# A change to a kernel

A Trainium2 kernel in Tile. Each change is traced through the code before it is run; then its result is given, and at the end why.

## The inputs

From the reference program:

~~~python
kernel_name = 'mk_sandwich_d1_jaxref_r8_2bfc5d'
~~~

The reference program's inputs, by name, type and shape:

~~~text
L0_attn_x: float32 [8, 512, 128]
L0_attn_wq: float32 [1, 128, 128]
L0_attn_wk: float32 [1, 128, 128]
L0_attn_wv: float32 [1, 128, 128]
L0_attn_wo: float32 [1, 128, 128]
L0_ffn_g1: float32 [128]
L0_ffn_g2: float32 [128]
L0_ffn_w_down: float32 [128, 64]
L0_ffn_wq: float32 [64, 64]
L0_ffn_wk: float32 [64, 64]
L0_ffn_wv: float32 [64, 64]
L0_ffn_w_up: float32 [64, 128]
L0_ffn_router_w: float32 [128, 8]
L0_ffn_w1: float32 [8, 128, 256]
L0_ffn_w2: float32 [8, 256, 128]
L0_ffn_w3: float32 [8, 128, 256]
~~~

## The kernel

This version passes the check below. Parts that the changes do not touch are left out, as marked.

~~~python
from contextlib import ExitStack
import concourse.bass as bass
import concourse.tile as tile
from concourse import mybir
from concourse.masks import make_identity
from concourse._compat import with_exitstack
F32 = mybir.dt.float32
BF16 = mybir.dt.bfloat16
I32 = mybir.dt.int32
AF = mybir.ActivationFunctionType
ALU = mybir.AluOpType
AX = mybir.AxisListType
P = 128
EPS = 1e-5
NEG = -1e30
NEG_BF = -(2.0**100)
@with_exitstack
def kernel_body(
    ctx: ExitStack,
    tc: tile.TileContext,
    x: bass.AP,
    a_wq: bass.AP,
    a_wk: bass.AP,
    a_wv: bass.AP,
    a_wo: bass.AP,
    g1: bass.AP,
    g2: bass.AP,
    w_down: bass.AP,
    f_wq: bass.AP,
    f_wk: bass.AP,
    f_wv: bass.AP,
    w_up: bass.AP,
    router_w: bass.AP,
    w1: bass.AP,
    w2: bass.AP,
    w3: bass.AP,
    rope_a: bass.AP,
    rope_f: bass.AP,
    out: bass.AP,
):
    nc = tc.nc
    B, T, D = x.shape
    NT = T // P
# ... lines 44 to 50 stand in the diff
    GT = GB * NT
    const = ctx.enter_context(tc.tile_pool(name="const", bufs=1))
    keep = ctx.enter_context(tc.tile_pool(name="keep", bufs=1))
# ... lines 54 to 59 stand in the diff
            psum[name] = stack.enter_context(
                tc.tile_pool(name=f"ps_{name}_{n}", bufs=n, space=bass.MemoryType.PSUM)
            )
    def wide(name):
        return psum["wide"].tile([P, 2, 512], F32, tag="wide", name=name)
    def bank(name):
        return psum["bank"].tile([P, 512], F32, tag="bank", name=name)
    x_all = keep.tile([P, B * NT, D], F32, name="x_all")
    for b in range(B):
        nc.sync.dma_start(
            out=x_all[:, b * NT : (b + 1) * NT, :],
            in_=x[b].rearrange("(t p) d -> p t d", p=P),
        )
    wqk = const.tile([P, 2, 2, D], F32, name="wqk")
    for i, w in enumerate((a_wq, a_wk)):
        nc.scalar.dma_start(out=wqk[:, i, 0, :], in_=w[0])
        nc.scalar.dma_start(out=wqk[:, i, 1, 0 : D // 2], in_=w[0][:, D // 2 : D])
        nc.scalar.dma_start(out=wqk[:, i, 1, D // 2 : D], in_=w[0][:, 0 : D // 2])
    ropea = const.tile([P, 2, T], F32, name="ropea")
    nc.scalar.dma_start(out=ropea, in_=rope_a)
    wv = const.tile([P, D], F32, name="wv")
    nc.scalar.dma_start(out=wv, in_=a_wv[0])
    wo = const.tile([P, D], F32, name="wo")
    nc.scalar.dma_start(out=wo, in_=a_wo[0])
    wdown = const.tile([P, L], F32, name="wdown")
    nc.gpsimd.dma_start(out=wdown, in_=w_down)
    wqkv = const.tile([L, 3, L], F32, name="wqkv")
    for i, w in enumerate((f_wq, f_wk, f_wv)):
        nc.gpsimd.dma_start(out=wqkv[:, i, :], in_=w)
    wup = const.tile([L, D], F32, name="wup")
    nc.gpsimd.dma_start(out=wup, in_=w_up)
    wr = const.tile([P, E], F32, name="wr")
    nc.gpsimd.dma_start(out=wr, in_=router_w)
    g1c = const.tile([P, 1], F32, name="g1c")
    nc.gpsimd.dma_start(out=g1c, in_=g1.rearrange("(p o) -> p o", o=1))
    g2c = const.tile([P, 1], F32, name="g2c")
    nc.gpsimd.dma_start(out=g2c, in_=g2.rearrange("(p o) -> p o", o=1))
    ropef = const.tile([P, NT, 2, HD], F32, name="ropef")
    nc.gpsimd.dma_start(out=ropef, in_=rope_f.rearrange("(t p) s d -> p t s d", p=P))
    w1s = const.tile([P, E, F], F32, name="w1s")
    w3s = const.tile([P, E, F], F32, name="w3s")
    w2s = const.tile([P, E, FC, D], F32, name="w2s")
    for s in range(2):
        es = slice(s * E // 2, (s + 1) * E // 2)
        nc.sync.dma_start(out=w1s[:, es, :], in_=w1[es].rearrange("e d f -> d e f"))
        nc.sync.dma_start(out=w3s[:, es, :], in_=w3[es].rearrange("e d f -> d e f"))
        nc.sync.dma_start(
            out=w2s[:, es, :, :], in_=w2[es].rearrange("e (c f) d -> f e c d", f=P)
        )
    ident = const.tile([P, P], F32, name="ident")
# ... lines 110 to 148 stand in the diff
    half = const.tile([P, 2 * GT], F32, name="half")
    nc.gpsimd.memset(half, -0.5)
    def root(x, tag):
        n = x.shape[1]
        y = stat.tile([P, n], F32, tag=f"root_{tag}", name=f"root_{tag}")
        nc.gpsimd.tensor_tensor(y, x, half[:, :n], ALU.pow)
        return y
    def moments(src, n0, tag, n=NT):
        st = stat.tile([P, n, 6], F32, tag="bnst", name=f"bnst_{tag}_{n0}")
        mv = stat.tile([P, n, 2], F32, tag=f"mv_{tag}", name=f"mv_{tag}_{n0}")
        for i in range(n):
            nc.vector.bn_stats(st[:, i, :], src[:, n0 + i, :])
# ... lines 161 to 163 left out
    def ln_stats(src, n0, tag, n=NT):
        mv = moments(src, n0, tag, n)
        ve = stat.tile([P, n], F32, tag="ve", name=f"ve_{tag}_{n0}")
        nc.vector.tensor_scalar(ve, mv[:, :, 1], EPS, None, ALU.add)
        return mv, root(ve, tag)
    def ln_apply(dst, src, st, i):
        mv, rstd = st
        nc.vector.tensor_scalar(
            dst, src, mv[:, i, 0:1], rstd[:, i : i + 1], ALU.subtract, ALU.mult
        )
    def rms_stats(src, n0, tag, n=NT):
        ss = stat.tile([P, n], F32, tag="ss", name=f"ss_{tag}_{n0}")
        for i in range(n):
            sq = work.tile([P, D], F32, tag="sq", name=f"sq_{tag}_{n0}_{i}", bufs=1)
            nc.scalar.activation(
                sq, src[:, n0 + i, :], AF.Square, accum_out=ss[:, i : i + 1]
            )
        ve = stat.tile([P, n], F32, tag="ve", name=f"vr_{tag}_{n0}")
        nc.vector.tensor_scalar(ve, ss, 1.0 / D, EPS, ALU.mult, ALU.add)
        return root(ve, tag)
    def transposed(src, name, rows=P):
        ps = bank(name)
# ... lines 186 to 191 stand in the diff
        nc.gpsimd.tensor_scalar(d, d, -1.0, None, ALU.mult)
        return d
    x_stats, h_scale = {}, {}
    def stats_x(batches):
        st = ln_stats(x_all, batches[0] * NT, "x", len(batches) * NT)
        for i, b in enumerate(batches):
            x_stats[b] = st[0][:, i * NT : (i + 1) * NT, :], st[1][:, i * NT : (i + 1) * NT]
    class Wide:
        def __init__(self, b):
            self.b = b
            self.tiles = slice(b * NT, (b + 1) * NT)
            self.probs, self.roped = [], []
        def norm(self):
            b = self.b
            mv, rstd = x_stats.pop(b)
            shift = minus_product(mv[:, :, 0], rstd, "shift_x", f"shift_x_{b}")
            self.xn = work.tile([P, NT, D], F32, tag="xn", name=f"xn_{b}")
            for t in range(NT):
                nc.scalar.activation(
                    self.xn[:, t, :],
# ... lines 212 to 216 left out
        def turn(self):
            ps = transposed(self.xn, f"xnT_ps_{self.b}")
            self.xnT = work.tile([P, T], F32, tag="xnT", name=f"xnT_{self.b}")
            nc.scalar.copy(self.xnT, ps)
        def project(self, i):
            b = self.b
            pq = wide(f"pq_{b}_{i}")
            for s in range(2):
                nc.tensor.matmul(pq[:, s, :], wqk[:, i, s, :], self.xnT, start=True, stop=True)
            two = deep.tile([P, 2, T], F32, tag="pk", name=f"two_{b}_{i}", bufs=5)
            nc.vector.tensor_tensor(two, pq, ropea, ALU.mult)
            r = work.tile([P, T], F32, tag=f"roped{i}", name=f"roped_{b}_{i}", bufs=1)
            nc.gpsimd.tensor_tensor(r, two[:, 0, :], two[:, 1, :], ALU.add)
            self.roped.append(r)
        def values(self):
            pv = bank(f"pv_{self.b}")
            for t in range(NT):
# ... lines 234 to 240 stand in the diff
            self.v = work.tile([P, NT, D], F32, tag="v", name=f"v_{self.b}")
            nc.scalar.copy(self.v, pv.rearrange("p (t d) -> p t d", d=D))
        def scores(self, half):
            b = self.b
            q, k = self.roped
            if half == 0:
                self.sums = work.tile([P, NT], F32, tag="sums", name=f"sums_{b}")
            sc = wide(f"sc_{b}_{half}")
            for i in range(2):
                t = 2 * half + i
                n = (t + 1) * P
                nc.tensor.matmul(sc[:, i, :n], q[:, t * P : n], k[:, :n], start=True, stop=False)
                nc.tensor.matmul(sc[:, i, t * P : n], ident, mask_a, start=False, stop=True)
            for i in range(2):
                t = 2 * half + i
                n = (t + 1) * P
                nmax = deep.tile([P, 1], F32, tag="nmax", name=f"nmax_{b}_{t}")
                nc.vector.tensor_reduce(nmax, sc[:, i, :n], AX.X, ALU.max, negate=True)
                p = deep.tile([P, T], F32, tag="p", name=f"p_{b}_{t}")
                nc.scalar.activation(
                    p[:, :n],
                    sc[:, i, :n],
                    AF.Exp,
                    bias=nmax,
                    accum_out=self.sums[:, t : t + 1],
                )
# ... lines 267 to 312 stand in the diff
        def norm_result(self):
            self.r = ln_stats(h_all, self.b * NT, "r")
            self.shift = minus_product(
                self.r[0][:, :, 0], self.r[1], "shift_r", f"shift_r_{self.b}"
            )
        def add_result(self):
            n0 = self.b * NT
            for t in range(NT):
                nc.scalar.activation(
                    h_all[:, n0 + t, :],
                    h_all[:, n0 + t, :],
# ... lines 324 to 327 left out
        def add(self):
            nc.gpsimd.tensor_tensor(
                x_all[:, self.tiles, :], x_all[:, self.tiles, :], h_all[:, self.tiles, :], ALU.add
            )
        def norm_sum(self):
# ... lines 333 to 335 left out
            nc.vector.tensor_scalar(ve[:, :NT], mv[:, :, 1], EPS, None, ALU.add)
            nc.vector.tensor_scalar(ve[:, NT:], mv[:, :, 1], 1.0 + EPS, EPS**2, ALU.mult, ALU.add)
            kept = keep.tile([P, 2, 2 * NT], F32, name=f"h_scale_{b}")
            nc.gpsimd.tensor_tensor(kept[:, 0, :], ve, half[:, : 2 * NT], ALU.pow)
            for i in range(2):
                at = slice(i * NT, (i + 1) * NT)
                nc.gpsimd.tensor_tensor(kept[:, 1, at], mv[:, :, 0], kept[:, 0, at], ALU.mult)
            nc.gpsimd.tensor_scalar(kept[:, 1, :], kept[:, 1, :], -1.0, None, ALU.mult)
            h_scale[b] = kept
    def split(thirds, x, shape, tag, name, bufs):
        a, b, c = thirds
        nc.gpsimd.tensor_copy(a, x)
        r = work.tile(shape, F32, tag=tag, name=name, bufs=bufs)
        nc.gpsimd.tensor_tensor(r, x, a, ALU.subtract)
        yield
        nc.gpsimd.tensor_copy(b, r)
        nc.gpsimd.tensor_tensor(c, r, b, ALU.subtract)
    made = {}
    def scaled(dst, b, t, i):
        nc.gpsimd.tensor_scalar(
            dst,
            x_all[:, b * NT + t, :],
            h_scale[b][:, 0, i + t : i + t + 1],
            h_scale[b][:, 1, i + t : i + t + 1],
# ... lines 360 to 513 stand in the diff
            for j, pair in parts:
                n = T - j * P
                for i in range(2):
# ... lines 517 to 528 stand in the diff
                [P, 2, T], F32, tag="pk", name=f"pk_{self.name}_{parts[0][0]}_{parts[0][1]}", bufs=5
            )
            c = 0
# ... lines 532 to 551 stand in the diff
                    vpads[self.g][:, j, h, :],
                    self.p[j, h // 2][:, h % 2, :],
                    start=(self.g == 0 and j == 0),
# ... lines 555 to 564 stand in the diff
        pn8 = pn.rearrange("p (n d) -> p n d", d=2 * HD)
        rinv = work.tile([P, NT * H], F32, tag="frinv", name=f"frinv_{b}")
        nc.vector.reciprocal(rinv, pn8[:, :, HD])
        o_nat = work.tile([P, NT, L], F32, tag="o_nat", name=f"o_nat_{b}", bufs=1)
        nc.vector.tensor_tensor(
            o_nat.rearrange("p t (h d) -> p (t h) d", d=HD),
            pn8[:, :, 0:HD],
            rinv.unsqueeze(2).to_broadcast([P, NT * H, HD]),
            ALU.mult,
        )
# ... lines 575 to 583 stand in the diff
        for t in range(NT):
            nc.tensor.matmul(
                pu[:, t * P : (t + 1) * P], onT[:, t * P : (t + 1) * P], wup, start=True, stop=True
            )
        n = slice(b * NT, (b + 1) * NT)
        nc.vector.tensor_tensor(
            h_all[:, n, :], h_all[:, n, :], pu.rearrange("p (t d) -> p t d", d=D), ALU.add
        )
    def route(gr):
        n0 = gr * GT
        rs = rms_stats(h_all, n0, "t", GT)
        yield
        logits = work.tile([P, GT, E], F32, tag="logits", name=f"logits_{gr}")
        for bb in range(GB):
            b = gr * GB + bb
            ts = work.tile([P, NT, D], F32, tag="xn", name=f"ts_{b}")
            for t in range(NT):
                i = bb * NT + t
                nc.vector.tensor_scalar(
                    ts[:, t, :], h_all[:, n0 + i, :], rs[:, i : i + 1], None, ALU.mult
                )
            yield
            ps = transposed(ts, f"tT_ps_{b}")
            nc.scalar.activation(tT_all[:, b, :], ps, AF.Copy, scale=g2c)
            yield
            pl = bank(f"pl_{b}")
            for t in range(NT):
                nc.tensor.matmul(
                    pl[:, t * E : (t + 1) * E],
                    tT_all[:, b, t * P : (t + 1) * P],
                    wr,
                    start=True,
                    stop=True,
                )
            nc.vector.tensor_copy(
                logits[:, bb * NT : (bb + 1) * NT, :],
                pl[:, : NT * E].rearrange("p (t e) -> p t e", e=E),
            )
            yield
        def tmp(tag):
            return work.tile([P, GT, E], F32, tag=tag, name=f"{tag}_{gr}")
        def one(tag):
            return work.tile([P, GT], F32, tag=tag, name=f"{tag}_{gr}")
        def spread(a):
            return a.unsqueeze(2).to_broadcast([P, GT, E])
        orders = order.unsqueeze(1).to_broadcast([P, GT, E])
        tt, red = nc.vector.tensor_tensor, nc.vector.tensor_reduce
        top = one("top")
        red(top, logits, AX.X, ALU.max)
        tt(logits, logits, spread(top), ALU.subtract)
        probs = tmp("probs")
        nc.scalar.activation(probs, logits, AF.Exp)
        yield
        total = one("total")
        red(total, probs, AX.X, ALU.add)
        rtotal = one("rtotal")
        nc.vector.reciprocal(rtotal, total)
        tt(probs, probs, spread(rtotal), ALU.mult)
        def first_of_largest(src, n):
            m = one(f"m{n}")
            red(m, src, AX.X, ALU.max)
            eq = tmp("eq")
            tt(eq, src, spread(m), ALU.is_equal)
            tt(eq, eq, orders, ALU.mult)
# ... lines 648 to 652 left out
        yield
        m1, oh1 = first_of_largest(probs, 1)
        yield
        rest = tmp("rest")
        nc.vector.scalar_tensor_tensor(rest, oh1, -2.0, probs, ALU.mult, ALU.add)
        m2, oh2 = first_of_largest(rest, 2)
        yield
        tt(oh1, oh1, oh2, ALU.add)
        tt(oh1, oh1, probs, ALU.mult)
        tt(m1, m1, m2, ALU.add)
        rm = one("rm")
        nc.vector.reciprocal(rm, m1)
        tt(gate_all[:, n0 : n0 + GT, :], oh1, spread(rm), ALU.mult)
    def experts(b):
        def hidden(e):
            hid = deep.tile([P, FC, T], F32, tag="pk", name=f"hid_{b}_{e}", bufs=5)
            for c in range(FC):
                ph = wide(f"ph_{b}_{e}_{c}")
# ... lines 671 to 678 left out
                sil = deep.tile([P, T], F32, tag="p", name=f"sil_{b}_{e}_{c}")
                nc.scalar.activation(sil, ph[:, 0, :], AF.Silu)
                nc.vector.tensor_tensor(hid[:, c, :], sil, ph[:, 1, :], ALU.mult)
            return hid
        def collect(e, hid):
            py = bank(f"py_{b}_{e}")
# ... lines 685 to 693 left out
            for t in range(NT):
                n = b * NT + t
                nc.vector.scalar_tensor_tensor(
# ... lines 697 to 700 left out
                    ALU.mult,
                    ALU.add,
                )
        pending = None
        for e in range(E):
            hid = hidden(e)
            if pending is not None:
# ... lines 708 to 710 left out
    def finish(b):
        st = ln_stats(h_all, b * NT, "o", NT)
        y = work.tile([P, NT, D], F32, tag="xn", name=f"y_{b}")
        for t in range(NT):
            ln_apply(y[:, t, :], h_all[:, b * NT + t, :], st, t)
        nc.gpsimd.tensor_tensor(y, y, x_all[:, b * NT : (b + 1) * NT, :], ALU.add)
        nc.sync.dma_start(out=out[b].rearrange("(t p) d -> p t d", p=P), in_=y)
    side, later = [], []
    def step(tasks):
        while tasks:
            try:
                next(tasks[0])
                return True
            except StopIteration:
                tasks.pop(0)
    def aside():
        step(side) or step(later)
    N = B * NG
    units = [Unit(n) for n in range(N)]
# ... lines 730 to 812 stand in the diff
            w = batches[b - 2] if 0 <= b - 2 < B else None
            if nxt:
                nxt.norm()
            if w:
                w.norm_result()
            if u:
                u.project(0)
            if w:
                w.add_result()
            if v:
                v.turn_probs(0)
                v.turn_probs(1)
            if w:
# ... lines 826 to 831 stand in the diff
            if u:
# ... lines 833 to 873 stand in the diff
    for _ in route(1):
        pass
    for b in range(1, B):
        experts(b)
        finish(b - 1)
    finish(B - 1)
_INS = [
    "L0_attn_x",
    "L0_attn_wq",
    "L0_attn_wk",
    "L0_attn_wv",
# ... lines 885 to 898 left out
def _tables(length, width, head):
    import numpy as np
    f = np.float32
    pos = np.arange(length, dtype=f)
    half = width // 2
    freq = np.power(f(10000.0), -np.arange(half, dtype=f) / f(half)).astype(f)
    rad = (freq[:, None] * pos[None, :]).astype(f)
    cos, sin = np.cos(rad), np.sin(rad)
    mult = f(width ** (-0.5))
    rope_a = np.stack([np.concatenate([cos, cos]), np.concatenate([-sin, sin])], axis=1) * mult
    inv = (f(1.0) / np.power(f(10000.0), np.arange(0, head, 2, dtype=f) / f(head))).astype(f)
# ... lines 910 to 913 left out
    return np.ascontiguousarray(rope_a, dtype=f), np.ascontiguousarray(rope_f, dtype=f)
def kernel(**inputs):
# ... lines 916 to 918 left out
    from concourse import mybir as _mybir
    from concourse.bass_utils import run_bass_kernel_spmd as _run
    nc = _bacc.Bacc("TRN2", target_bir_lowering=False, num_devices=1)
    arrays, args = {}, []
    _, length, width = inputs["L0_attn_x"].shape
    rope_a, rope_f = _tables(length, width, inputs["L0_ffn_wq"].shape[0] // 16)
    given = [(name, inputs[name]) for name in _INS] + [("rope_a", rope_a), ("rope_f", rope_f)]
    for name, value in given:
        a = _np.ascontiguousarray(value)
        arrays[f"in_{name}_dram"] = a
        args.append(nc.dram_tensor(f"in_{name}_dram", a.shape, _mybir.dt.from_np(a.dtype), kind="ExternalInput").ap())
    for i, (shape, dtype) in enumerate(_OUTS):
        dt = _mybir.dt.from_np(_np.dtype(dtype))
        args.append(nc.dram_tensor(f"out_{i}_dram", shape, dt, kind="ExternalOutput").ap())
# ... lines 933 to 937 left out
~~~

## The check

Each version is built for the chip and then run in the instruction-level simulator with its race detector on. The run must end, and the outputs must be finite and agree with the reference within bounds. A version can fail by a data race, a semaphore race, a deadlock, NaN or inf, wrong values, a read of memory that it has not written, or a refusal by the build. The simulator fills memory that was never written with NaN and refuses most reads of bytes that still belong to an earlier tile. Tile gives a tile its slot at its first write; tiles of one tag take their slots in the order in which the code first writes them, while other ready work may be reordered; a deadlock over slots is found when the kernel is built. The race detector takes semaphore waits and drains, with what follows from them, as order. Queue order serves between TensorE's matmuls and transposes, except in the row-tile case below; on another engine it does not order a compute instruction's write after an earlier compute instruction's read, whatever the distance. It also counts as data races, when nothing orders them, two engines on one PSUM bank and 32-partition quadrant, reads included; two matmuls from different row tiles of one tiling mode into one bank and quadrant; and two Pool instructions in which different Q7 cores both read or both write the same 16 partitions, the cores being counted from each operand's start partition. A wait on an engine's compute instruction covers its earlier compute instructions. Most reads of SBUF or PSUM bytes last written under another tensor's name are refused, padding included.

## Change 1, to the kernel above

~~~diff
--- before.py
+++ after.py
@@ -44,7 +44,7 @@
     L = w_down.shape[1]
     H, HD, HP = 16, 4, 32
     NG = H // 4
-    HR, S9 = 64, 9 * HD
+    HR, S3, S9 = P // 2, 3 * HD, 9 * HD
     E, _, F = w1.shape
     FC = F // P
     GB = B // 2
@@ -54,6 +54,7 @@
     work = ctx.enter_context(tc.tile_pool(name="work", bufs=2))
     deep = ctx.enter_context(tc.tile_pool(name="deep", bufs=4))
     stat = ctx.enter_context(tc.tile_pool(name="stat", bufs=2))
+    dram = ctx.enter_context(tc.tile_pool(name="dram", bufs=1, space=bass.MemoryType.DRAM))
     psum = {}
     def banks(stack, **bufs):
         for name, n in bufs.items():
@@ -110,39 +111,51 @@
     make_identity(nc, ident)
     ident_bf = const.tile([P, P], BF16, name="ident_bf")
     nc.vector.tensor_copy(ident_bf, ident)
-    def causal(name, dtype, fill, queries_on_partitions):
-        m = const.tile([P, P], dtype, name=name)
+    mask_a = const.tile([P, P], F32, name="mask_a")
+    nc.gpsimd.memset(mask_a, 0.0)
+    nc.gpsimd.affine_select(
+        out=mask_a,
+        in_=mask_a,
+        compare_op=ALU.is_ge,
+        fill=NEG,
+        base=0,
+        pattern=[[-1, P]],
+        channel_multiplier=1,
+    )
+    def half_masks(name, sign):
+        m = const.tile([P, 2, P], BF16, name=name)
         nc.gpsimd.memset(m, 0.0)
-        sign = 1 if queries_on_partitions else -1
-        nc.gpsimd.affine_select(
-            out=m,
-            in_=m,
-            compare_op=ALU.is_ge,
-            fill=fill,
-            base=0,
-            pattern=[[-sign, P]],
-            channel_multiplier=sign,
-        )
+        for i in range(2):
+            for h in range(2):
+                at = m[i * HR : (i + 1) * HR, h, :]
+                nc.gpsimd.affine_select(
+                    out=at,
+                    in_=at,
+                    compare_op=ALU.is_ge,
+                    fill=NEG_BF,
+                    base=sign * HR * h,
+                    pattern=[[-sign, P]],
+                    channel_multiplier=sign,
+                )
         return m
-    mask_a = causal("mask_a", F32, NEG, True)
-    mask_q = causal("mask_q", BF16, NEG_BF, True)
-    mask_k = causal("mask_k", BF16, NEG_BF, False)
+    mask_q = half_masks("mask_q", -1)
+    mask_k = half_masks("mask_k", 1)
     order = const.tile([P, E], F32, name="order")
     for e in range(E):
         nc.gpsimd.memset(order[:, e : e + 1], float(E - e))
-    fills = []
-    def ring(name, n, width, dtype, ones):
-        pads = []
-        for i in range(n):
-            pad = keep.tile([P, NT, 4, width], dtype, name=f"{name}{i}")
-            fills.append((pad, 0.0))
-            if ones(i) is not None:
-                fills.append((pad[:, :, :, ones(i)], 1.0))
-            pads.append(pad)
-        return pads
-    qpads = ring("qpad", 3, HR, BF16, lambda i: None)
-    kpads = ring("kpad", 2, HR, BF16, lambda i: slice(S9, S9 + 3))
-    vpads = ring("vpad", NG, HP, F32, lambda i: slice(i * 2 * HD + HD, i * 2 * HD + HD + 1))
+    q_rows, k_rows = [], []
+    for i in range(2):
+        q_rows.append(keep.tile([P, H // 2, T], BF16, name=f"q_rows{i}"))
+        rows = keep.tile([P, H // 2, T], BF16, name=f"k_rows{i}")
+        for h in range(2):
+            nc.vector.memset(rows[h * HR + HP : (h + 1) * HR], 1.0)
+        k_rows.append(rows)
+    vpads = []
+    for i in range(NG):
+        pad = keep.tile([P, NT, 4, HP], F32, name=f"vpad{i}")
+        nc.vector.memset(pad, 0.0)
+        nc.vector.memset(pad[:, :, :, i * 2 * HD + HD : i * 2 * HD + HD + 1], 1.0)
+        vpads.append(pad)
     h_all = keep.tile([P, B * NT, D], F32, name="h_all")
     tT_all = keep.tile([P, B, T], F32, name="tT_all")
     gate_all = keep.tile([P, B * NT, E], F32, name="gate_all")
@@ -186,6 +199,15 @@
         for t in range(NT):
             nc.tensor.transpose(ps[:rows, t * P : (t + 1) * P], src[:, t, :], ident)
         return ps
+    wvo = const.tile([P, D], F32, name="wvo")
+    def fuse_projections():
+        ps = bank("wvo_ps")
+        nc.tensor.transpose(ps[:, :P], wv, ident)
+        wvT = work.tile([P, D], F32, tag="sq", name="wvT", bufs=1)
+        nc.scalar.copy(wvT, ps[:, :P])
+        ps = bank("wvo_ps2")
+        nc.tensor.matmul(ps[:, :P], wvT, wo, start=True, stop=True)
+        nc.scalar.copy(wvo, ps[:, :P])
     def minus_product(a, b, tag, name):
         d = stat.tile([P, b.shape[1]], F32, tag=tag, name=name)
         nc.gpsimd.tensor_tensor(d, a, b, ALU.mult)
@@ -234,7 +256,7 @@
                 nc.tensor.matmul(
                     pv[:, t * P : (t + 1) * P],
                     self.xnT[:, t * P : (t + 1) * P],
-                    wv,
+                    wvo,
                     start=True,
                     stop=True,
                 )
@@ -267,46 +289,35 @@
                 self.probs.append(p)
         def turn_probs(self, t):
             b = self.b
+            n, at = (t + 1) * P, t * (t + 1) // 2 * P
             if t == 0:
-                self.pT = work.tile([P, NT, T], F32, tag="pT", name=f"pT_{b}", bufs=1)
+                self.pT = work.tile([P, 10 * P], F32, tag="pT", name=f"pT_{b}", bufs=1)
             ps = bank(f"pT_ps_{b}_{t}")
             for j in range(t + 1):
                 nc.tensor.transpose(
                     ps[:, j * P : (j + 1) * P], self.probs[t][:, j * P : (j + 1) * P], ident
                 )
-            dst = self.pT[:, 0 : t + 1, t * P : (t + 1) * P]
-            src = ps.rearrange("p (j c) -> p j c", c=P)[:, 0 : t + 1, :]
             if t < 2:
-                nc.vector.tensor_copy(dst, src)
+                nc.vector.tensor_copy(self.pT[:, at : at + n], ps[:, :n])
             else:
-                nc.scalar.copy(dst, src)
+                nc.scalar.copy(self.pT[:, at : at + n], ps[:, :n])
         def weigh(self):
-            po = bank(f"po_{self.b}")
-            for j in range(NT):
-                nc.tensor.matmul(
-                    po[:, j * P :],
-                    self.v[:, j, :],
-                    self.pT[:, j, j * P :],
-                    start=(j == 0),
-                    stop=(j == NT - 1),
-                )
-            self.oT = work.tile([P, T], F32, tag="oT", name=f"oT_{self.b}")
-            nc.scalar.copy(self.oT, po)
+            self.pr = bank(f"pr_{self.b}")
+            for t in range(NT):
+                for j in range(t + 1):
+                    at = (t * (t + 1) // 2 + j) * P
+                    nc.tensor.matmul(
+                        self.pr[:, t * P : (t + 1) * P],
+                        self.pT[:, at : at + P],
+                        self.v[:, j, :],
+                        start=(j == 0),
+                        stop=(j == t),
+                    )
             self.rinv = work.tile([P, NT], F32, tag="rinv", name=f"rinv_{self.b}")
             nc.vector.reciprocal(self.rinv, self.sums)
-        def result(self):
-            pr = bank(f"pr_{self.b}")
-            for t in range(NT):
-                nc.tensor.matmul(
-                    pr[:, t * P : (t + 1) * P],
-                    self.oT[:, t * P : (t + 1) * P],
-                    wo,
-                    start=True,
-                    stop=True,
-                )
             nc.vector.tensor_tensor(
                 h_all[:, self.tiles, :],
-                pr.rearrange("p (t d) -> p t d", d=D),
+                self.pr.rearrange("p (t d) -> p t d", d=D),
                 self.rinv.unsqueeze(2).to_broadcast([P, NT, D]),
                 ALU.mult,
             )
@@ -360,154 +371,177 @@
             ALU.mult,
             ALU.add,
         )
+    wqk4 = const.tile([L, 2, 2, HD, H], F32, name="wqk4")
+    rope4 = const.tile([P, 2, T], F32, name="rope4")
+    def prepare():
+        for s in range(2):
+            for i in range(2):
+                for d in range(HD):
+                    nc.gpsimd.tensor_copy(
+                        wqk4[:, s, i, d, :].rearrange("l (g c) -> l c g", g=NG),
+                        wqkv[:, i, :].rearrange("l (c g d) -> l c g d", g=NG, d=HD)[
+                            :, :, :, d ^ s
+                        ],
+                    )
+            yield
+        wide4 = work.tile([P, NT * 2, P], F32, tag="two4", name="rope_wide", bufs=1)
+        for i in range(2):
+            nc.vector.tensor_copy(
+                wide4[:, :, i * L : (i + 1) * L].rearrange("p n (d h) -> p n d h", h=H),
+                ropef.rearrange("p t s d -> p (t s) d").unsqueeze(3).to_broadcast(
+                    [P, NT * 2, HD, H]
+                ),
+            )
+            yield
+        for s in range(2):
+            ps = transposed(wide4[:, s::2, :], f"rope_ps_{s}")
+            nc.scalar.copy(rope4[:, s, :], ps)
+            yield
     def ffn_front(b):
-        hs = work.tile([P, NT, D], F32, tag="xn", name=f"hs_{b}")
+        hs = work.tile([P, NT, D], F32, tag="hs", name=f"hs_{b}", bufs=1)
         for t in range(NT):
             scaled(hs[:, t, :], b, t, NT)
-            yield
+            if t % 2:
+                yield
         ps = transposed(hs, f"hT_ps_{b}")
-        hT = work.tile([P, T], F32, tag="xnT", name=f"hT_{b}")
+        hT = work.tile([P, T], F32, tag="hT", name=f"hT_{b}", bufs=1)
         nc.scalar.activation(hT, ps, AF.Copy, scale=g1c)
         yield
         pc = bank(f"pc_{b}")
         nc.tensor.matmul(pc[:L, :], wdown, hT, start=True, stop=True)
-        cT = work.tile([L, T], F32, tag="cT", name=f"cT_{b}")
+        cT = work.tile([L, T], F32, tag="cT", name=f"cT_{b}", bufs=1)
         nc.scalar.copy(cT, pc[:L, :])
         yield
-        pw = wide(f"pqkv_{b}").rearrange("p a (c n) -> p (a c) n", c=2)
+        pqk = wide(f"pqk_{b}")
+        for s in range(2):
+            nc.tensor.matmul(
+                pqk[:, s, :],
+                wqk4[:, s].rearrange("l i d h -> l (i d h)"),
+                cT,
+                start=True,
+                stop=True,
+            )
+        two = work.tile([P, 2, T], F32, tag="two4", name=f"two4_{b}", bufs=1)
+        nc.vector.tensor_tensor(two, pqk, rope4, ALU.mult)
+        yield
+        pv = bank(f"pvs_{b}")
         for t in range(NT):
             nc.tensor.matmul(
-                pw[:, t, : 3 * L],
+                pv[:, t * L : (t + 1) * L],
                 cT[:, t * P : (t + 1) * P],
-                wqkv.rearrange("p a n -> p (a n)"),
+                wqkv[:, 2, :],
                 start=True,
                 stop=True,
             )
-        qk = pw[:, :, : 2 * L].rearrange("p t (h d) -> p t h d", d=HD)
-        straight = work.tile([P, NT, 2 * H, HD], F32, tag="straight", name=f"straight_{b}", bufs=1)
-        nc.vector.tensor_tensor(
-            straight,
-            qk,
-            ropef[:, :, 0, :].unsqueeze(2).to_broadcast([P, NT, 2 * H, HD]),
-            ALU.mult,
+        vs = work.tile([P, NT, H, HD], F32, tag="vs", name=f"vs_{b}")
+        nc.scalar.copy(vs, pv[:, : NT * L].rearrange("p (t h d) -> p t h d", h=H, d=HD))
+        rot = work.tile([P, T], F32, tag="hs", name=f"rot_{b}", bufs=1)
+        nc.gpsimd.tensor_tensor(rot, two[:, 0, :], two[:, 1, :], ALU.add)
+        yield
+        thirds = work.tile([P, 3, T], BF16, tag="thirds", name=f"thirds_{b}", bufs=1)
+        yield from split(
+            [thirds[:, i, :] for i in range(3)], rot, [P, T], "hT", f"left_{b}", 1
         )
-        crossed = work.tile([P, NT, 2 * H, HD], F32, tag="crossed", name=f"crossed_{b}", bufs=1)
-        for i in range(2):
-            nc.vector.tensor_tensor(
-                crossed[:, :, :, i::2],
-                qk[:, :, :, 1 - i :: 2],
-                ropef[:, :, 1, i::2].unsqueeze(2).to_broadcast([P, NT, 2 * H, HD // 2]),
-                ALU.mult,
-            )
-        vs = work.tile([P, NT, H, HD], F32, tag="vs", name=f"vs_{b}")
-        nc.scalar.copy(vs, pw[:, :, 2 * L : 3 * L].rearrange("p t (h d) -> p t h d", d=HD))
-        yield
-        rot = straight
-        nc.gpsimd.tensor_tensor(rot, straight, crossed, ALU.add)
-        yield
-        thirds = work.tile([P, NT, 2 * H, 5 * HD], BF16, tag="thirds", name=f"thirds_{b}")
-        yield from split(
-            [thirds[:, :, :, i * HD : (i + 1) * HD] for i in range(3)],
-            rot,
-            [P, NT, 2 * H, HD],
-            "crossed",
-            f"left_{b}",
-            1,
-        )
-        yield
-        nc.gpsimd.tensor_copy(
-            thirds[:, :, H : 2 * H, 3 * HD : 5 * HD], thirds[:, :, H : 2 * H, 0 : 2 * HD]
-        )
-        made[b] = thirds, vs
+        q_dram = dram.tile([3, HD, H, T], BF16, name=f"q_dram_{b}")
+        k_dram = dram.tile([5, HD, H, T], BF16, name=f"k_dram_{b}")
+        for dst, src in (
+            (q_dram, thirds[:L]),
+            (k_dram[0:3], thirds[L:]),
+            (k_dram[3:5], thirds[L:, 0:2, :]),
+        ):
+            nc.sync.dma_start(out=dst.rearrange("a d h t -> (d h) a t"), in_=src)
+        made[b] = q_dram, k_dram, vs
+        yield
+    def load_rows(b):
+        q_dram, k_dram = made[b][0:2]
+        for r in range(3):
+            for rows, src in (
+                (q_rows[b % 2], q_dram),
+                (k_rows[b % 2], k_dram[r : r + 3]),
+            ):
+                halves = src.rearrange("a d (p i) t -> i (a d) p t", i=2)
+                for i in range(2):
+                    at = i * HR + r * S3
+                    nc.sync.dma_start(out=rows[at : at + S3], in_=halves[i])
     class Unit:
         def __init__(self, n):
             self.b, self.g = divmod(n, NG)
             self.n = n
             self.name = f"{self.b}_{self.g}"
+            self.q, self.k = q_rows[self.b % 2], k_rows[self.b % 2]
             self.p = {}
             self.sc = {}
-        def rows(self, pad, first, step):
-            for r in range(3):
-                nc.gpsimd.tensor_copy(
-                    pad[:, :, :, r * 3 * HD : (r + 1) * 3 * HD],
-                    made[self.b][0][
-                        :, :, first + self.g : first + H : NG, r * step : r * step + 3 * HD
-                    ],
-                )
-        def queries(self):
-            self.qpad = qpads[self.n % len(qpads)]
-            self.rows(self.qpad, 0, 0)
-        def keys(self):
-            self.kpad = kpads[self.n % len(kpads)]
-            self.rows(self.kpad, H, HD)
         def values(self):
             nc.gpsimd.tensor_copy(
                 vpads[self.g][:, :, :, self.g * 2 * HD : self.g * 2 * HD + HD],
-                made[self.b][1][:, :, self.g :: NG, :],
-            )
-        def turned(self, pad, tag, engine, bufs):
-            ps = psum["bank"].tile([P, 2, T], BF16, tag="bank", name=f"{tag}_{self.name}_ps")
-            for pair in range(2):
-                for t in range(NT):
-                    nc.tensor.transpose(
-                        ps[:, pair, t * P : (t + 1) * P],
-                        pad[:, t, 2 * pair : 2 * pair + 2, :].rearrange("p h r -> p (h r)"),
-                        ident_bf,
-                    )
-            sb = deep.tile([P, 2, T], BF16, tag=tag, name=f"{tag}_{self.name}", bufs=bufs)
-            if engine is nc.scalar:
-                nc.scalar.copy(sb, ps)
-            else:
-                nc.vector.tensor_copy(sb, ps)
-            return sb
-        def turn_q(self):
-            self.qT = self.turned(self.qpad, "qT", nc.vector, 2)
-            self.nm = work.tile([P, NT, 4], F32, tag="nm", name=f"nm_{self.name}")
-        def turn_k(self):
-            self.kT = self.turned(self.kpad, "kT", nc.scalar, 3)
-        def turn_m(self):
-            self.mT = self.turned(self.qpad, "mT", nc.scalar, 2)
+                made[self.b][2][:, :, self.g :: NG, :],
+            )
+        def mask(self, out, which, i):
+            at = slice(i * HR, (i + 1) * HR)
+            for h in range(2):
+                nc.tensor.matmul(
+                    out[:, :, h * HR : (h + 1) * HR],
+                    which[at, h, :],
+                    ident_bf[at, at].unsqueeze(1).to_broadcast([HR, out.shape[1], HR]),
+                    start=False,
+                    stop=True,
+                )
         def rowwise(self, t, pairs):
-            n = (t + 1) * P
+            n, w = (t + 1) * P, len(pairs)
+            if not self.p and t == NT - 1:
+                self.nm = work.tile([P, 2, 2, NT], F32, tag="nm", name=f"nm_{self.name}")
             sc = self.sc[t, pairs] = wide(f"sm_{self.name}_{t}_{pairs[0]}")
             for c, pair in enumerate(pairs):
                 for i in range(2):
                     at = slice(i * HR, i * HR + S9)
                     nc.tensor.matmul(
                         sc[:, i, c * n : (c + 1) * n],
-                        self.qT[at, pair, t * P : n],
-                        self.kT[at, pair, :n],
+                        self.q[at, 2 * self.g + pair, t * P : n],
+                        self.k[at, 2 * self.g + pair, :n],
                         start=(c == 0),
                         stop=False,
                     )
+            for i in range(2):
+                blocks = sc[:, i, : w * n].rearrange("p (c n) -> p c n", n=n)
+                self.mask(blocks[:, :, t * P :], mask_q, i)
         def highest(self, t, pairs):
             n, w = (t + 1) * P, len(pairs)
             sc = self.sc.pop((t, pairs))
-            for i in range(2):
-                nc.tensor.matmul(
-                    sc[:, i, : w * n].rearrange("p (c n) -> p c n", n=n)[:, :, t * P : n],
-                    ident_bf,
-                    mask_q.unsqueeze(1).to_broadcast([P, w, P]),
-                    start=False,
-                    stop=True,
-                )
             nc.vector.tensor_reduce(
-                self.nm[:, t, :].rearrange("p (c i) -> p i c", i=2)[:, :, pairs[0] : pairs[0] + w],
+                self.nm[:, :, pairs[0] : pairs[0] + w, t],
                 sc[:, :, : w * n].rearrange("p i (c n) -> p i c n", n=n),
                 AX.X,
                 ALU.max,
                 negate=True,
             )
         def lower(self):
+            self.m3 = work.tile([P, 2, 3, 2, NT], BF16, tag="m3", name=f"m3_{self.name}")
             for _ in split(
-                [self.qpad[:, :, :, S9 + i] for i in range(3)],
+                [self.m3[:, :, k] for k in range(3)],
                 self.nm,
-                [P, NT, 4],
+                [P, 2, 2, NT],
                 "nmr",
                 f"nmr_{self.name}",
                 2,
             ):
                 pass
+        def turn_m(self):
+            n = 2 * 3 * 2 * NT
+            ps = psum["bank"].tile([P, 2, T], BF16, tag="bank", name=f"m3T_{self.name}_ps")
+            nc.tensor.transpose(
+                ps[:n, 0, :P], self.m3.rearrange("p i k c t -> p (i k c t)"), ident_bf
+            )
+            m3T = work.tile([n, P], BF16, tag="m3T", name=f"m3T_{self.name}")
+            nc.vector.tensor_copy(m3T, ps[:n, 0, :P])
+            for i in range(2):
+                for k in range(3):
+                    at, row = (3 * i + k) * 2 * NT, i * HR + S9 + k
+                    nc.sync.dma_start(
+                        out=self.q[row : row + 1, 2 * self.g : 2 * self.g + 2, :].rearrange(
+                            "r p (t c) -> r (p t) c", c=P
+                        ),
+                        in_=m3T[at : at + 2 * NT, :],
+                    )
         def columnwise(self, parts):
             sc = self.sc[parts] = wide(f"sT_{self.name}_{parts[0][0]}_{parts[0][1]}")
             c = 0
@@ -517,12 +551,16 @@
                     at = slice(i * HR, i * HR + S9 + 3)
                     nc.tensor.matmul(
                         sc[:, i, c : c + n],
-                        self.kT[at, pair, j * P : (j + 1) * P],
-                        self.mT[at, pair, j * P :],
+                        self.k[at, 2 * self.g + pair, j * P : (j + 1) * P],
+                        self.q[at, 2 * self.g + pair, j * P :],
                         start=(c == 0),
                         stop=False,
                     )
+                last = c
                 c += n
+            for i in range(2):
+                blocks = sc[:, i, : last + P].rearrange("p (c n) -> p c n", n=P)
+                self.mask(blocks[:, :: max(last // P, 1), :], mask_k, i)
         def weights(self, parts):
             sc = self.sc.pop(parts)
             p = deep.tile(
@@ -532,20 +570,11 @@
             for j, pair in parts:
                 last, c = c, c + T - j * P
                 self.p[j, pair] = p[:, :, last:c]
-            blocks = sc[:, :, : last + P].rearrange("p i (c n) -> p i c n", n=P)
-            for i in range(2):
-                nc.tensor.matmul(
-                    blocks[:, i, :: max(last // P, 1), :],
-                    ident_bf,
-                    mask_k.unsqueeze(1).to_broadcast([P, len(parts), P]),
-                    start=False,
-                    stop=True,
-                )
             nc.scalar.activation(p[:, :, :c], sc[:, :, :c], AF.Exp, scale=HD**-0.5)
         def weigh(self, j):
             if (self.g, j) == (0, 0):
                 made[self.b] += (psum["po"].tile([P, T], F32, tag="po", name=f"po_{self.b}"),)
-            po = made[self.b][2]
+            po = made[self.b][3]
             for h in range(4):
                 nc.tensor.matmul(
                     po[h * HP : (h + 1) * HP, j * P :],
@@ -555,10 +584,11 @@
                     stop=(self.g == NG - 1 and j == 2),
                 )
     def ffn_back(b):
-        po = made.pop(b)[2]
-        oT = work.tile([P, T], F32, tag="oT", name=f"foT_{b}")
+        po = made.pop(b)[3]
+        oT = work.tile([P, T], F32, tag="oT", name=f"foT_{b}", bufs=1)
         nc.scalar.copy(oT, po)
-        yield
+        return back_steps(b, oT)
+    def back_steps(b, oT):
         pn = bank(f"pn_{b}")
         for t in range(NT):
             nc.tensor.transpose(pn[:, t * P : (t + 1) * P], oT[:, t * P : (t + 1) * P], ident)
@@ -575,9 +605,10 @@
         yield
         for t in range(NT):
             scaled(h_all[:, b * NT + t, :], b, t, 0)
-            yield
+            if t % 2:
+                yield
         ps = transposed(o_nat, f"onT_ps_{b}", rows=L)
-        onT = work.tile([L, T], F32, tag="cT", name=f"onT_{b}")
+        onT = work.tile([L, T], F32, tag="cT", name=f"onT_{b}", bufs=1)
         nc.scalar.copy(onT, ps[:L, :])
         yield
         pu = bank(f"pu_{b}")
@@ -730,83 +761,58 @@
     def period(n):
         def of(i):
             return units[i] if 0 <= i < N else None
-        before, u, v, w = of(n - 1), of(n), of(n + 1), of(n + 2)
+        before, u, nxt, v = of(n - 1), of(n), of(n + 1), of(n + 2)
         A, C, AC = (0,), (1,), (0, 1)
-        if u and u.g == 2 and u.b + 2 < B:
+        if u and u.g == 0 and 0 < u.b < B - 1:
+            load_rows(u.b + 1)
+        if u and u.g == 1 and u.b + 2 < B:
             side.append(ffn_front(u.b + 2))
-        if v:
-            v.rowwise(3, A)
-            v.highest(3, A)
-        if w:
-            w.values()
-            w.queries()
-        if before:
-            before.weigh(1)
-            before.weigh(3)
-        aside()
-        if u:
-            u.turn_m()
-        if v:
-            v.rowwise(3, C)
-            v.highest(3, C)
+        def both(t, pairs, parts):
+            if v:
+                v.rowwise(t, pairs)
+            if u and parts:
+                u.columnwise(parts)
+            if v:
+                v.highest(t, pairs)
+            if u and parts:
+                u.weights(parts)
+        both(3, A, ((0, 0),))
         if before:
             before.weigh(2)
             if before.g == NG - 1:
-                side.insert(0, ffn_back(before.b))
+                side.append(ffn_back(before.b))
                 if before.b == GB - 1:
                     later.append(route(0))
-        aside()
+        yield
+        both(3, C, ((0, 1),))
+        if nxt:
+            nxt.turn_m()
+        yield
+        both(2, A, ((1, 0), (3, 0)))
+        if u:
+            u.values()
+            u.weigh(0)
+        yield
+        both(2, C, ((1, 1), (3, 1)))
+        yield
+        both(1, AC, ((2, 0), (2, 1)))
+        if u:
+            u.weigh(1)
+            u.weigh(3)
+        yield
+        both(0, AC, None)
         if v:
-            v.rowwise(2, A)
-        if u:
-            u.columnwise(((0, 0),))
-            u.weights(((0, 0),))
-        if v:
-            v.highest(2, A)
-        if w:
-            w.keys()
-        aside()
-        if v:
-            v.rowwise(2, C)
-        if u:
-            u.columnwise(((0, 1),))
-            u.weights(((0, 1),))
-        if v:
-            v.highest(2, C)
-        if w:
-            w.turn_q()
-        aside()
-        if v:
-            v.rowwise(1, AC)
-        if u:
-            u.columnwise(((1, 0), (3, 0)))
-            u.weights(((1, 0), (3, 0)))
-        if v:
-            v.highest(1, AC)
-        aside()
-        if v:
-            v.rowwise(0, AC)
-        if u:
-            u.columnwise(((1, 1), (3, 1)))
-            u.weights(((1, 1), (3, 1)))
-        if v:
-            v.highest(0, AC)
             v.lower()
-        if w:
-            w.turn_k()
-        aside()
-        if u:
-            u.columnwise(((2, 0), (2, 1)))
-            u.weights(((2, 0), (2, 1)))
-            u.weigh(0)
-        aside()
+        yield
     def wide_attention():
         batches = [Wide(b) for b in range(B)]
         for g in ([0], [1]):
             stats_x(g)
         batches[0].norm()
         batches[0].turn()
+        fuse_projections()
         for b in range(B + 2):
+            yield b
             u = batches[b] if b < B else None
             nxt = batches[b + 1] if b + 1 < B else None
             v = batches[b - 1] if 0 <= b - 1 < B else None
@@ -826,6 +832,7 @@
                 w.add()
             if u:
                 u.project(1)
+            yield b
             if v:
                 v.turn_probs(2)
                 v.turn_probs(3)
@@ -833,41 +840,47 @@
                 u.values()
             if w:
                 w.norm_sum()
+            yield b
             if v:
                 v.weigh()
             if b + 2 < B:
                 stats_x([b + 2])
             if u:
                 u.scores(0)
+            yield b
             if nxt:
                 nxt.turn()
             if u:
                 u.scores(1)
-            if v:
-                v.result()
-            for f in fills[3 * b : 3 * b + 3]:
-                nc.gpsimd.memset(*f)
-            if b >= B - 1:
-                for _ in range(5):
-                    step(side)
+            yield b
+    def front_and_rows(b):
+        yield from ffn_front(b)
+        load_rows(b)
     with tc.manual_schedule():
-        side.append(ffn_front(0))
-        side.append(ffn_front(1))
+        steps = wide_attention()
+        setup = [prepare()]
+        side += [front_and_rows(0), front_and_rows(1)]
+        first = [period(-2)]
         with ExitStack() as stage:
             banks(stage, wide=2, bank=4)
-            wide_attention()
+            for b in steps:
+                if b > B:
+                    break
+                if b < 3:
+                    step(setup)
+                else:
+                    step(side) or step(first)
+            while step(side) or step(first):
+                pass
     banks(ctx, wide=3, bank=1, po=1)
     with tc.manual_schedule():
-        while 0 not in made:
-            step(side)
-        for w in units[:1]:
-            w.values()
-            w.queries()
-            w.keys()
-            w.turn_q()
-            w.turn_k()
-        for n in range(-1, N + 1):
-            period(n)
+        for _ in period(-1):
+            next(steps, None)
+        for _ in steps:
+            pass
+        for n in range(N + 1):
+            for _ in period(n):
+                aside()
         while side or later:
             aside()
     experts(0)
~~~

### Trace

1. The hunks in order.
 - Constants: HR=64, S3=12, S9=36. A `dram` pool is added.
 - Masks: `mask_a` is inlined. `mask_q` and `mask_k` become [P,2,P] bf16.
 - Rings: `q_rows` and `k_rows` (two each) replace the `qpad` and `kpad` rings. `vpads` is filled at once.
 - `fuse_projections` makes `wvo`, and `values` of `Wide` uses it.
 - `pT` is packed to 10·P, `weigh` writes `pr` directly, and `result` goes.
 - `prepare` makes `wqk4` and `rope4`. `ffn_front` computes q/k transposed and writes `q_dram` and `k_dram`. `load_rows` brings them back.
 - `Unit`: masks move into `rowwise` and `columnwise`, `nm` is laid out [P,2,2,NT], and `m3` and `m3T` are new.
 - `ffn_back` is split. `period` and `wide_attention` become generators.

2. Masks. `half_masks("mask_q", -1)` keeps where -64h - p + c >= 0, p counted inside the half. `mask` uses it as stationary [64,128] with a 64×64 identity, so output row m, column 64h+c' receives `which[c',h,m]`. It stays 0 where m >= 64h+c', which is query >= key. `mask_k` with sign 1 gives the other orientation. The two row tiles start at partitions 0 and 64. Does any bank see both? Row tile i writes only `sc[:, i, ...]`, and `wide` is [P,2,512] F32, one 2 KiB bank per i. That is one row tile per bank of `sc`, so the two never access one of its banks at the same time, which the Trainium skill's PSUM page forbids.

3. Column selection in `columnwise`. Parts ((1,0),(3,0)) have n=384 and 128, so last=384, blocks 0..3 and step 3 give diagonals 0 and 3. Parts ((2,0),(2,1)) have last=256 and step 2, giving 0 and 2. Part ((0,0),) has last=0 and one block. All diagonal.

4. Fused projection. `wvT` is wv transposed; `matmul(ps, wvT, wo)` is wv·wo. `weigh` then computes pT.T·v, scaled by `rinv`. The offset for t=3, j=3 is (6+3)·128, inside 10·128. Each t's `start=(j == 0)` clears the bank's bits after the previous group has ended, so no open sum is lost. Values agree.

5. Head order. `wqk4[..., (g c)]` reads original head c·4+g. `load_rows` splits h' = 2p+i; a unit uses p = 2g+pair, so h' = 4g+2·pair+i and c = 2·pair+i. `values` takes heads `self.g :: NG`, again c in order. The `d ^ s` pairing matches the old crossed product. Rows r·12 of q hold thirds 0..2, and k holds thirds r..r+2 out of [0,1,2,0,1], so nine products result. Rows 36..38 of k keep the 1.0 from the memset of 32..63, because loads cover only 0..35.

6. Tasks. `prepare` needs 6 yields; b=0,1,2 give 15 steps. `ffn_front(0)` starts at b=3, after `norm_sum` of batch 0 in iteration 2. `step(first)` runs only once `side` is empty, so `period(-2)` starts after both `load_rows` calls. The break at b=B+1 leaves only batch B-1's `w` work, which uses no PSUM; `next(steps, None)` resumes it. `wide4` and `two` share tag "two4" at 4 KiB each and are used one after the other.

7. `made`. It is now (q_dram, k_dram, vs), and po is appended as index 3; `weigh` and `ffn_back` read [3], `values` reads [2]. Consistent.

8. `turn_m`'s DMA. The target is [1,8,128] on one partition and the source m3T[at:at+8,:] is [8,128]. The element counts are equal (1024) and the order (c t) matches. Whether the builder accepts the extra leading 1 is not shown by the printed lines, so no verdict rests on it.

9. Who writes `nm`? In `period(-2)`, v is unit 0. `both(3, A, ...)` calls `v.rowwise(3, (0,))`. The condition `if not self.p and t == NT - 1` is true: `self.p` is {} and t=3=NT-1. Tile nm#1 is made, and `highest(3, A)` writes `self.nm[:, :, 0:1, 3]` of nm#1.

10. Next comes `both(3, C, ...)`, which calls `v.rowwise(3, (1,))`. Is the condition now false? `self.p` is filled only in `weights` (`self.p[j, pair] = ...`), and that runs for `u`, two periods after the unit was `v`. So `self.p` is still empty and t is again 3. The line runs a second time, and `self.nm` is rebound to nm#2. Nothing copies nm#1 across, and the condition never looks at `pairs`.

11. Writes into nm#2 follow: (3,C) writes pair 1, t=3; (2,A) and (2,C) write both pairs at t=2; (1,AC) and (0,AC) write both pairs at t=1 and t=0. That is 7 of the 8 (pair, t) places, each for i=0,1. Place pair 0, t=3 is never written.

12. The reader: `lower` calls `split(..., self.nm, [P, 2, 2, NT], ...)`, whose first line `nc.gpsimd.tensor_copy(a, x)` reads the whole of `self.nm`, then `tensor_tensor(r, x, a, ALU.subtract)` reads it again. Does something close the hole? No memset of `nm` exists. Tag "nm" has bufs=2 from `work`, so nm#1 and nm#2 of unit 0 take the two slots. nm#2's hole in its slot has never been written by anyone. For unit 1, nm#2 takes the second slot again, with the same hole.

13. Consequence if execution went on: the hole is the negated maximum of queries 384..511 for pair 0. NaN would go through `m3`, `turn_m` and the `q_rows` row into `columnwise` and the Exp. The bad read itself comes first, at unit 0's `lower` in `period(-2)`.

14. Weighing. The unwritten read is certain on every schedule, since it follows from the program text alone. NaN in outputs is its downstream form, and a refusal over the DMA's shapes in step 8 is only possible. The forecast is a read of never-written bytes of the second `nm` tile in `lower`.

Verdict before the run: it reads memory that it has not written, or goes out of bounds (chance of passing: 4 in 100).

### Result

The version deadlocked.

~~~text
DeadlockException: Deadlock detected!
Tile vs_2_1991 (needed by I-1992, InstTensorCopy from kernel.py::437) is waiting for a slot of tag 'vs' of pool 'work' (bufs=2); all of that tag's slots are held by vs_0_798, vs_1_1131.
Tile m3T_0_3_ps_2039 (needed by I-2040, InstMatmult from kernel.py::531) is waiting for a slot of tag 'bank' of pool 'ps_bank_1' (bufs=1); all of that tag's slots are held by pvs_2_1986.
If the tiles on a line above must be live at the same time, raise bufs= for their tag or give some of them another tag.
  line 946, in kernel: with _tile.TileContext(nc) as tc:
~~~

## Trying a fix

The message says that `vs_2` waits for one of the two `vs` slots, held by `vs_0` and `vs_1`, and that the transpose into `m3T_0_3_ps` waits for the one `bank` slot, held by `pvs_2`. `ffn_front(2)` joins `side` in period 1; its sixth step, that period's last `aside`, writes `pvs_2` and copies it to `vs_2`. The change moved `values` from the unit two periods ahead to `u.values()`, so units (0,2) and (0,3) read `vs_0` only in periods 2 and 3. Period 2 first needs the bank for `turn_m` of (0,3): a cycle. The last read must precede that sixth step. Calling `v.values()` there puts it in period 1 without a third slot. Separately, step 10's rebinding of `nm` is real and would show next; only pair 0 may create the tile.

~~~diff
--- before.py
+++ after.py
@@ -489,5 +489,5 @@
         def rowwise(self, t, pairs):
             n, w = (t + 1) * P, len(pairs)
-            if not self.p and t == NT - 1:
+            if t == NT - 1 and pairs[0] == 0:
                 self.nm = work.tile([P, 2, 2, NT], F32, tag="nm", name=f"nm_{self.name}")
             sc = self.sc[t, pairs] = wide(f"sm_{self.name}_{t}_{pairs[0]}")
@@ -790,6 +790,7 @@
         yield
         both(2, A, ((1, 0), (3, 0)))
+        if v:
+            v.values()
         if u:
-            u.values()
             u.weigh(0)
         yield
~~~

Unit (0,3) now copies from `vs_0` in the third part of period 1, before the sixth step of `ffn_front(2)`; later batches repeat this spacing. Each `vpads[g]` is refilled in period n for unit n+2, after unit n-2 finished with `weigh(2)` in period n-1, so four pads suffice and no space is added. One `nm` per unit receives all eight places. The remaining risk is a race or a further fault in the new masks, row loads or DMAs, which no simulation has yet reached. Chance of passing: 77 in 100.

The patched version stopped with an error in the simulator.

~~~text
RuntimeError: I-1235: start=False matmul into sm_0_0_3_0_1231 outside an open accumulation group in that PSUM bank (none started, already stopped, or the data belongs to another group): missing start=True?
~~~

### A second try, on top of the first

The build now passes, so the first try's slot cause was right; a fault that the deadlock hid now shows. `sm_0_0_3_0` is the score tile of unit (0,0), t=3, pair 0. After its name's number 1231, `rowwise` issues one matmul per i with `start=True, stop=False`, then `mask` for i=0: likely I-1232, I-1233, I-1234 for h=0, and I-1235 for h=1. The former single mask matmul closed its bank's group. The new `mask` issues two into one bank, both with `start=False, stop=True`, so h=0 closes the group and h=1 adds outside it. `start=True` would clear the bank's bits and lose sums. Only the last half, h=1, may stop. `columnwise` calls the same `mask`, so one line mends both.

~~~diff
--- before.py
+++ after.py
@@ -485,5 +485,5 @@
                     ident_bf[at, at].unsqueeze(1).to_broadcast([HR, out.shape[1], HR]),
                     start=False,
-                    stop=True,
+                    stop=(h == 1),
                 )
         def rowwise(self, t, pairs):
~~~

Each bank i now has one group: the first score matmul opens it, later scores and the h=0 mask leave it open, and the h=1 mask closes it before `highest` or `weights` reads. The final matmul covers only some columns, as the former mask did. No tile, slot or matmul is added. What remains is the unsimulated part: `turn_m`'s row DMAs, the reloaded row halves, and possible races between them and the matmuls. Chance of passing: 80 in 100.

The patched version passed the check.

The run confirms the simulator's check for all three edits together, though not on a chip; the `nm` edit was never tested alone. The slot cycle is cured without added space. The patch gives up the change's late `values`. The `stop` edit satisfies the simulator's group rule; by the Trainium skill's PSUM page `last_mm` acts like no flag on trn2, so that edit only quiets the check. The first try's "The last read must precede that sixth step" holds only while `vs` has two slots. Its claim that the rebinding of `nm` "would show next" was wrong: the mask matmul I-1235 sits in `rowwise(3, A)` of unit (0,0), ahead of that unit's `lower`, so the group error would have come first.

## Why change 1 failed

The rule is that the slots of one tag go in written order of first write, and a tile still to be read keeps its slot; the first comes from the check, and the second shows in the message, where `vs_0` still holds its slot. Before the change, `w.values()` ran two units ahead and the front was queued at `u.g == 2`, so batch 0's last read of `vs` was written first.

The second rule is the simulator's: as its message puts it for the mask matmuls here, a matmul with `start=False` needs an open group in its PSUM bank. One mask matmul per bank had kept it.

On a chip. The build stops while the instructions are being ordered, so no program exists and nothing reaches a chip.

The trace in hindsight. Step 7 is true of the indices, but it closed `made` as "Consistent" without asking how long `vs` lives. Step 6 followed `side` through the fronts of batches 0 and 1 and never came to `ffn_front(2)`. No step ran `period(1)` with its six `aside()` calls against `work.tile(..., tag="vs", ...)`, whose pool has bufs=2. Counting the front's segments beside `u.values()` at units 2 and 3 would have shown three live tiles.

Step 2 checked the mask's values and row tiles and did not follow `start` and `stop` through its two matmuls per bank.

The finding of steps 9 to 13 stands in the code, but its effect was never run: the build stopped first, and the first try mended it before any simulation. The patched version makes the tile once, under `if t == NT - 1 and pairs[0] == 0:`. Step 14's ranking failed because it called that read certain without first checking that ordering could finish. Even in a program that built, the second mask matmul in `rowwise` would have stopped the simulator before `lower` of unit 0.

To carry over. When a change moves a tile's last reader later or the first write of a later tile of its tag earlier, count by period how many tiles of that tag are live at the new tile's first write and compare with bufs. Do this before ranking any fault that needs a built program. When one matmul is split into several, follow `start` and `stop` through each bank as well.
